# A change to a kernel

A Trainium2 kernel in Tile for eight cores. Each change is traced through the code before it is run; then its result is given, and at the end why.

## The inputs

From the reference program:

~~~python
kernel_name = 'mk_macaron_d1_jaxref_r8_fc11b5'
_drawn_inputs = setup_float32
def setup_float32(seed: int=0):
    np.random.seed(seed)
    _w = jnp.asarray
    def _L0_attn_setup():
        import math
        import jax, jax.numpy as jnp
        import numpy as np
        EMBED_DIM = 128
        NUM_HEADS = 16
        HEAD_DIM = EMBED_DIM // NUM_HEADS
        def _xavier(key, fan_in, fan_out):
            lim = math.sqrt(6.0 / (fan_in + fan_out))
            return jax.random.uniform(key, (fan_out, fan_in), jnp.float32, -lim, lim)
        key = jax.random.key(0)
        kx, kq, kk, kv, ko = jax.random.split(key, 5)
        B, L = (4, 256)
        x = jax.random.normal(kx, (B, L, EMBED_DIM), jnp.float32)
        return {'x': x, 'wq': _xavier(kq, EMBED_DIM, EMBED_DIM), 'bq': jnp.zeros((EMBED_DIM,), jnp.float32), 'wk': _xavier(kk, EMBED_DIM, EMBED_DIM), 'bk': jnp.zeros((EMBED_DIM,), jnp.float32), 'wv': _xavier(kv, EMBED_DIM, EMBED_DIM), 'bv': jnp.zeros((EMBED_DIM,), jnp.float32), 'wo': _xavier(ko, EMBED_DIM, EMBED_DIM), 'bo': jnp.zeros((EMBED_DIM,), jnp.float32)}
    _L0_attn_in = _L0_attn_setup()
    def _L0_ffn_setup():
        import jax, jax.numpy as jnp
        import numpy as np
        EMB = 128
        FF = 4 * EMB
        def _ternary(w):
            scale = jnp.maximum(jnp.mean(jnp.abs(w)), 1e-08)
            w_t = jnp.clip(jnp.round(w / scale), -1.0, 1.0)
            return w + jax.lax.stop_gradient(w_t - w)
        key = jax.random.key(0)
        kx, k1, k2, kb1, kb2 = jax.random.split(key, 5)
        x = jax.random.normal(kx, (4, 256, EMB), dtype=jnp.float32)
        lim1 = 1.0 / np.sqrt(EMB)
        lim2 = 1.0 / np.sqrt(FF)
        W1 = jax.random.uniform(k1, (FF, EMB), jnp.float32, -lim1, lim1)
        b1 = jax.random.uniform(kb1, (FF,), jnp.float32, -lim1, lim1)
        W2 = jax.random.uniform(k2, (EMB, FF), jnp.float32, -lim2, lim2)
        b2 = jax.random.uniform(kb2, (EMB,), jnp.float32, -lim2, lim2)
        return {'x': x, 'W1': W1, 'b1': b1, 'W2': W2, 'b2': b2}
    _L0_ffn_in = _L0_ffn_setup()
    _d = {'L0_attn_x': _L0_attn_in['x'], 'L0_attn_wq': _L0_attn_in['wq'], 'L0_attn_bq': _L0_attn_in['bq'], 'L0_attn_wk': _L0_attn_in['wk'], 'L0_attn_bk': _L0_attn_in['bk'], 'L0_attn_wv': _L0_attn_in['wv'], 'L0_attn_bv': _L0_attn_in['bv'], 'L0_attn_wo': _L0_attn_in['wo'], 'L0_attn_bo': _L0_attn_in['bo'], 'L0_ffn_W1': _L0_ffn_in['W1'], 'L0_ffn_b1': _L0_ffn_in['b1'], 'L0_ffn_W2': _L0_ffn_in['W2'], 'L0_ffn_b2': _L0_ffn_in['b2']}
    _x0 = _d['L0_attn_x']
    _d['L0_attn_x'] = jax.random.normal(jax.random.fold_in(jax.random.key(0), 1), (16, 512, 128), dtype=_x0.dtype)
    del _x0
    return _d
def setup_float32(seed=0):
    import zlib
    import numpy as np
    out = dict(_drawn_inputs(seed))
    spreads = {'L0_attn_bq': (0.0, 0.8),
     'L0_attn_bk': (0.0, 2.0),
     'L0_attn_bv': (0.0, 0.8),
     'L0_attn_bo': (0.0, 2.0)}
    factors = {'L0_attn_wq': 8.0,
     'L0_attn_wk': 8.0,
     'L0_attn_wv': 8.0,
     'L0_attn_wo': 8.0,
     'L0_ffn_b1': 8.0,
     'L0_ffn_b2': 64.0}
    for name, (base, spread) in spreads.items():
        noise = np.random.default_rng([zlib.crc32(name.encode()), seed]).standard_normal(out[name].shape)
        drawn = base * np.exp(spread * noise) if base else spread * noise
        out[name] = jnp.asarray(drawn.astype(out[name].dtype))
    for name, factor in factors.items():
        out[name] = (out[name] * factor).astype(out[name].dtype)
    return out
def setup_inputs():
    return {k: jnp.asarray(v).astype(jnp.bfloat16) for k, v in setup_float32(0).items()}
~~~

## The kernel

This version passes the check below.

~~~python
import concourse.bass as bass
import concourse.tile as tile
from concourse import mybir
from concourse.masks import make_identity
F32 = mybir.dt.float32
F16 = mybir.dt.float16
U32 = mybir.dt.uint32
I32 = mybir.dt.int32
U16 = mybir.dt.uint16
BF16 = mybir.dt.bfloat16
ALU = mybir.AluOpType
ACT = mybir.ActivationFunctionType
AX = mybir.AxisListType
MS = 64.0
SHIFT = 70.0
ZMAX = 1e33
def input_shard_spec():
    return {"L0_attn_x": (("core_a", "core_b", "hbm"), None, None)}
def kernel(tc, ins, outs):
    nc = tc.nc
    x, out = ins["L0_attn_x"], outs[0]
    NB = x.shape[0]
    E = mybir.EngineType
    with (
        tc.tile_pool(name="const", bufs=1) as cp,
        tc.tile_pool(name="work", bufs=2) as wp,
        tc.tile_pool(name="pp", bufs=7) as pp,
        tc.tile_pool(name="psS", bufs=2, space=bass.MemoryType.PSUM) as psS,
        tc.tile_pool(name="psM", bufs=3, space=bass.MemoryType.PSUM) as psM,
        tc.manual_schedule(engines={E.PE, E.Activation, E.DVE, E.Pool}),
    ):
        xin = [cp.tile([128, 4, 128], BF16, name=f"xin{b}") for b in range(NB)]
        xv = [x[b].rearrange("(p c) d -> p c d", c=4) for b in range(NB)]
        w1 = cp.tile([128, 4, 128], BF16, name="w1")
        w2 = cp.tile([128, 512], BF16, name="w2")
        wl = {n: cp.tile([128, 128], BF16, name=n) for n in ("wq", "wk", "wv", "wo")}
        b1b = cp.tile([128, 4], BF16, name="b1b")
        b2b = cp.tile([128, 128], BF16, name="b2b")
        bob = cp.tile([128, 128], BF16, name="bob")
        brow = cp.tile([1, 1, 128], BF16, name="brow")
        bvc = cp.tile([128, 1], BF16, name="bvc")
        nc.scalar.dma_start(out=w1[:], in_=ins["L0_ffn_W1"].rearrange("(p c) d -> p c d", c=4))
        nc.sync.dma_start(out=xin[0][:], in_=xv[0])
        nc.sync.dma_start(out=w2[:], in_=ins["L0_ffn_W2"][:, :])
        nc.scalar.preload_act_table_set("gelu_and_others")
        nc.scalar.dma_start(out=xin[1][:], in_=xv[1])
        nc.sync.dma_start(out=b1b[:], in_=ins["L0_ffn_b1"].rearrange("(p c) -> p c", c=4))
        nc.sync.dma_start(out=b2b[:], in_=ins["L0_ffn_b2"][:].partition_broadcast(128))
        for n in ("wk", "wq", "wv", "wo"):
            nc.sync.dma_start(out=wl[n][:], in_=ins["L0_attn_" + n][:, :])
        nc.sync.dma_start(out=brow[:, 0, :], in_=ins["L0_attn_bq"].rearrange("(o e) -> o e", o=1))
        nc.sync.dma_start(out=bvc[:], in_=ins["L0_attn_bv"].rearrange("(e o) -> e o", o=1))
        nc.sync.dma_start(out=bob[:], in_=ins["L0_attn_bo"][:].partition_broadcast(128))
        wz = cp.tile([128, 512], BF16, name="wz")
        nc.vector.memset(wz[:].bitcast(U32), 0)
        def warm(n, pool=psM):
            pw = pool.tile([128, 512], F32, tag="A" if pool is psM else "S", name="pw")
            for _ in range(n):
                nc.tensor.matmul(out=pw[:], lhsT=wz[:, 0:128], rhs=wz[:], start=True, stop=True)
        idb = cp.tile([128, 128], BF16, name="idb")
        make_identity(nc, idb[:])
        nhalf = cp.tile([128, 4], F32, name="nhalf")
        nc.gpsimd.memset(nhalf[:], -0.5)
        wqk = cp.tile([128, 2, 2, 8, 16], BF16, name="wqk")
        nc.vector.memset(wqk[:].rearrange("p a g j i -> p (a g j i)").bitcast(U32), 0)
        nmax = []
        for i in range(2):
            t = cp.tile([128, 2, 16, 16], BF16, name=f"nmax{i}")
            nc.vector.memset(t[:].rearrange("p a h i -> p (a h i)").bitcast(U32), 0)
            nmax.append(t)
        onesf = cp.tile([128, 128], F32, name="onesf")
        nc.vector.memset(onesf[:], 1.0 / 65536.0)
        c256 = cp.tile([128, 128], BF16, name="c256")
        nc.vector.memset(c256[:], 1.0 / 256.0)
        c128 = cp.tile([128, 128], BF16, name="c128")
        nc.vector.memset(c128[:], 1.0 / 128.0)
        browp = cp.tile([1, 3, 16, 16], F16, name="browp")
        nc.vector.memset(browp[:].rearrange("p a h i -> p (a h i)").bitcast(U32), 0)
        idh = cp.tile([128, 128], F16, name="idh")
        nc.gpsimd.tensor_copy(out=idh[:], in_=idb[:])
        vx = cp.tile([128, NB * 16, 4, 9], F16, name="vx")
        nc.gpsimd.memset(vx[:, :, :, 8:9], 1.0)
        kt = []
        for b in range(NB):
            t = cp.tile([128, 4, 16, 16], F16, name=f"kt{b}")
            nc.gpsimd.memset(t[:].rearrange("p c h i -> p (c h i)").bitcast(U32), 0)
            kt.append(t)
        negm = cp.tile([128, 1], F16, name="negm")
        nc.gpsimd.memset(negm[:], -1.0 / 512.0)
        def stats(st, xs, c):
            nc.vector.bn_stats(out=st[:, c, :], in_=xs[:, c, :])
        def rstd(mv, st, rs, c0, n):
            for c in range(c0, c0 + n):
                nc.vector.bn_aggr(out=mv[:, c, :], in_=st[:, c, :])
            nc.vector.tensor_scalar(out=rs[:, c0 : c0 + n], in0=mv[:, c0 : c0 + n, 1], scalar1=1e-5, scalar2=None, op0=ALU.add)
            nc.gpsimd.tensor_tensor(out=rs[:, c0 : c0 + n], in0=rs[:, c0 : c0 + n], in1=nhalf[:, :n], op=ALU.pow)
        def ln_tiles(n, tag):
            return [wp.tile([128, n, k] if k else [128, n], F32, tag=f"{tag}{nm}", name=nm) for nm, k in (("st", 6), ("mv", 2), ("rs", 0))]
        def ln_stats(xs, n, tag):
            st, mv, rs = ln_tiles(n, tag)
            for c0 in range(0, n, 2):
                stats(st, xs, c0)
                stats(st, xs, c0 + 1)
                rstd(mv, st, rs, c0, 2)
            return mv, rs
        def normalize(xs, n, tag, mv, rs, eng):
            xn = wp.tile([128, n, 128], F16, tag=tag + "xn", name="xn")
            for c in range(n):
                eng.tensor_scalar(out=xn[:, c, :], in0=xs[:, c, :], scalar1=mv[:, c, 0:1], scalar2=rs[:, c : c + 1],
                                  op0=ALU.subtract, op1=ALU.mult)
            return xn
        def turn(xn, n):
            ptt = psM.tile([128, n, 128], F16, tag="A", name="ptt")
            for c in range(n):
                nc.tensor.transpose(ptt[:, c, :], xn[:, c, :], idh[:])
            return ptt
        def ln_apply(xs, n, tag, mv, rs, xT=None):
            ptt = turn(normalize(xs, n, tag, mv, rs, nc.vector), n)
            if xT is None:
                xT = cp.tile([128, n, 128], F16, name=tag + "xT")
            nc.vector.tensor_copy(out=xT[:], in_=ptt[:])
            return xT
        def begin_hidden(n):
            return [begin_pair(n, c0) for c0 in (0, 2)]
        def begin_pair(n, c0):
            pair = psS.tile([128, 2, 512 if n > 2 else n * 128], F32, tag="S", name="ph")
            ph = pair[:, :, : n * 128]
            w = 1 if n > 2 else 2
            for c in range(0, 2, w):
                nc.tensor.matmul(out=ph[:, c : c + w, :], lhsT=b1T[:], rhs=idb[0:4, c0 + c : c0 + c + w].unsqueeze(2).to_broadcast([4, w, n * 128]),
                                 start=True, stop=False)
            return ph
        def hidden(xT, n, tag, phs=None):
            hs = wp.tile([128, 4, n, 128], F16, tag=tag + "h", name="hs")
            for c0 in (0, 2):
                yield hidden_pair(xT, n, hs, c0, phs[c0 // 2] if phs else begin_pair(n, c0))
        def hidden_pair(xT, n, hs, c0, ph=None):
            biased = ph is not None
            if not biased:
                pair = psS.tile([128, 2, 512 if n > 2 else n * 128], F32, tag="S", name="ph")
                ph = pair[:, :, : n * 128]
            for c in range(2):
                nc.tensor.matmul(out=ph[:, c, :], lhsT=w1T[:, c0 + c, :], rhs=xT.rearrange("p n t -> p (n t)"), start=not biased, stop=(not biased or c == 1 or n > 2))
            if biased:
                nc.scalar.activation(out=hs[:, c0 : c0 + 2].rearrange("p c n t -> p c (n t)"), in_=ph, func=ACT.Gelu)
            else:
                for c in range(2):
                    nc.scalar.activation(out=hs[:, c0 + c].rearrange("p n t -> p (n t)"), in_=ph[:, c, :], func=ACT.Gelu, bias=b1f[:, c0 + c : c0 + c + 1])
            return hs
        def hidden_b(xT, n, tag):
            hs = wp.tile([128, 4, n, 128], F16, tag=tag + "h", name="hs")
            for c0 in (0, 2):
                yield hidden_pair(xT, n, hs, c0)
        def all_of(gen):
            r = None
            for r in gen:
                pass
            return r
        def project_out(hs, n, py, resid):
            nc.tensor.matmul(out=py[:], lhsT=c256[:], rhs=b2b[:].unsqueeze(1).to_broadcast([128, n, 128]), start=True, stop=False)
            if resid is not None:
                nc.tensor.matmul(out=py[:], lhsT=idb[:], rhs=resid, start=False, stop=False)
            yield
            for c in range(4):
                for t in range(n):
                    nc.tensor.matmul(out=py[:, t, :], lhsT=hs[:, c, t, :], rhs=w2T[:, c, :], start=False, stop=(c == 3 and t == n - 1))
                yield
        wsum = cp.tile([128, 2], F32, name="wsum")
        thr = cp.tile([128, 2], F32, name="thr")
        nthr = cp.tile([128, 2], F32, name="nthr")
        def tern_sum(w, i, name):
            junk = cp.tile([128, 512], BF16, name=name + "j")
            nc.scalar.activation(out=junk[:], in_=w, func=ACT.Abs, accum_out=wsum[:, i : i + 1])
            pm = psM.tile([128, 512], F32, tag="A", name="pm")
            nc.tensor.matmul(out=pm[:, 0:1], lhsT=onesf[:], rhs=wsum[:, i : i + 1], start=True, stop=True)
            return pm
        def tern_cut(w, i, val, name, pm, between=None):
            nc.vector.tensor_scalar(out=thr[:, i : i + 1], in0=pm[:, 0:1], scalar1=1e-8, scalar2=0.5, op0=ALU.max, op1=ALU.mult)
            nc.vector.tensor_scalar(out=nthr[:, i : i + 1], in0=thr[:, i : i + 1], scalar1=-1.0, scalar2=None, op0=ALU.mult)
            pos = cp.tile([128, 512], BF16, name=name + "p")
            nc.vector.tensor_scalar(out=pos[:], in0=w, scalar1=thr[:, i : i + 1], scalar2=val, op0=ALU.is_gt, op1=ALU.mult)
            if between is not None:
                between()
            neg = cp.tile([128, 512], BF16, name=name + "n")
            nc.vector.tensor_scalar(out=neg[:], in0=w, scalar1=nthr[:, i : i + 1], scalar2=val, op0=ALU.is_lt, op1=ALU.mult)
            t = cp.tile([128, 512], BF16, name=name + "t")
            nc.vector.tensor_tensor(out=t[:], in0=pos[:], in1=neg[:], op=ALU.subtract)
            return t
        w1f = w1[:].rearrange("p c d -> p (c d)")
        warm(7)
        mv0, rs0 = ln_stats(xin[0], 4, "l10")
        pm1 = tern_sum(w1f, 0, "t1")
        warm(2)
        pm2 = tern_sum(w2[:], 1, "t2")
        warm(3)
        b1f = cp.tile([128, 4], F32, name="b1f")
        nc.gpsimd.tensor_copy(out=b1f[:], in_=b1b[:])
        xn0 = wp.tile([128, 4, 128], F16, tag="l10xn", name="xn")
        nmr = cp.tile([128, 4], F32, name="nmr")
        def apply0(c0):
            nc.vector.scalar_tensor_tensor(out=nmr[:, c0 : c0 + 2], in0=mv0[:, c0 : c0 + 2, 0], scalar=-1.0, in1=rs0[:, c0 : c0 + 2], op0=ALU.mult, op1=ALU.mult)
            for c in range(c0, c0 + 2):
                nc.scalar.activation(out=xn0[:, c, :], in_=xin[0][:, c, :], func=ACT.Identity, scale=rs0[:, c : c + 1], bias=nmr[:, c : c + 1])
        st1, mv1, rs1 = ln_tiles(4, "l11")
        stats(st1, xin[1], 0)
        stats(st1, xin[1], 1)
        apply0(0)
        stats(st1, xin[1], 2)
        stats(st1, xin[1], 3)
        t1 = tern_cut(w1f, 0, 1.0, "t1", pm1, lambda: apply0(2))
        w1T = cp.tile([128, 4, 128], F16, name="w1T")
        pt = psM.tile([128, 4, 128], BF16, tag="A", name="pt1")
        for c in range(4):
            nc.tensor.transpose(pt[:, c, :], t1[:, c * 128 : (c + 1) * 128], idb[:])
        nc.scalar.copy(out=w1T[:], in_=pt[:])
        ptt = turn(xn0, 4)
        xT1 = [cp.tile([128, 4, 128], F16, name=f"l1{b}xT") for b in range(NB)]
        nc.vector.tensor_copy(out=xT1[0][:], in_=ptt[:])
        rstd(mv1, st1, rs1, 0, 4)
        ids = cp.tile([128, 128], BF16, name="ids")
        nc.gpsimd.tensor_scalar(out=ids[:], in0=idb[:], scalar1=1.0 / MS, scalar2=0.0, op0=ALU.mult, op1=ALU.add)
        one1 = cp.tile([1, 1], F16, name="one1")
        nc.gpsimd.memset(one1[:], 1.0)
        nc.gpsimd.memset(browp[:, 1, :, 8:9], MS)
        nc.gpsimd.memset(browp[:, 2, :, 8:9], -SHIFT / MS)
        nc.gpsimd.tensor_scalar(out=browp[:, 0, :, 0:8], in0=brow[:, 0, :].rearrange("p (h i) -> p h i", h=16),
                                scalar1=0.25, scalar2=0.0, op0=ALU.mult, op1=ALU.add)
        bvb = cp.tile([128, 128], BF16, name="bvb")
        nc.gpsimd.tensor_copy(out=bvb[:], in_=bvc[:].to_broadcast([128, 128]))
        hs0 = all_of(hidden_b(xT1[0][:], 4, "f"))
        t2 = tern_cut(w2[:], 1, 0.5, "t2", pm2)
        p3 = psM.tile([128, 4, 128], BF16, tag="A", name="pt3")
        for i, n in enumerate(("wq", "wk", "wv", "wo")):
            nc.tensor.transpose(p3[:, i, :], wl[n][:], idb[:])
        py0 = psM.tile([128, 4, 128], F32, tag="po", bufs=1, name="py0")
        out0 = project_out(hs0, 4, py0, xin[0][:])
        next(out0)
        w2T = cp.tile([128, 4, 128], F16, name="w2T")
        pt = psM.tile([128, 4, 128], BF16, tag="A", name="pt2")
        t2v = t2[:].rearrange("d (p c) -> d c p", c=4)
        for c in range(4):
            nc.tensor.transpose(pt[:, c, :], t2v[:, c, :], idb[:])
        xn1 = wp.tile([128, 4, 128], F16, tag="l11xn", name="xn")
        def apply1(c0):
            for c in range(c0, c0 + 2):
                nc.vector.tensor_scalar(out=xn1[:, c, :], in0=xin[1][:, c, :], scalar1=mv1[:, c, 0:1], scalar2=rs1[:, c : c + 1], op0=ALU.subtract, op1=ALU.mult)
        apply1(0)
        nc.vector.tensor_copy(out=w2T[:], in_=pt[:])
        apply1(2)
        next(out0)
        next(out0)
        ptt = turn(xn1, 4)
        nc.vector.tensor_copy(out=xT1[1][:], in_=ptt[:])
        next(out0)
        next(out0)
        hs1 = all_of(hidden_b(xT1[1][:], 4, "f"))
        pb = psM.tile([128, 512], F32, tag="A", name="pb")
        for i in range(3):
            for g in range(2):
                nc.tensor.matmul(out=pb[:, i * 2 + g : i * 2 + g + 1], lhsT=browp[:, i, g * 8 : g * 8 + 8, :].rearrange("p j i -> p (j i)"),
                                 rhs=one1[:], start=True, stop=True)
        ptb = psM.tile([4, 128], BF16, tag="A", name="ptb")
        nc.tensor.transpose(ptb[:], b1b[:], idb[:])
        b1T = cp.tile([4, 128], BF16, name="b1T")
        mv, rs = ln_stats(py0, 4, "l20")
        for i in range(2):
            nc.vector.tensor_scalar(
                out=wqk[:, i, :, :, 0:8],
                in0=p3[:, i, :].rearrange("p (g j i) -> p g j i", g=2, j=8),
                scalar1=0.25 if i == 0 else 1.0, scalar2=None, op0=ALU.mult,
            )
        wkvo = cp.tile([128, 3, 128], BF16, name="wkvo")
        nc.vector.tensor_copy(out=wkvo[:], in_=p3[:, 1:4, :])
        bqk = cp.tile([128, 6], F32, name="bqk")
        nc.vector.tensor_copy(out=bqk[:], in_=pb[:, 0:6])
        mask = cp.tile([128, 8], F32, name="mask")
        nc.vector.tensor_reduce(out=mask[:], in_=idb[:].rearrange("p (j i) -> p j i", j=8), axis=AX.X, op=ALU.add)
        nc.vector.tensor_copy(out=b1T[:], in_=ptb[:])
        nc.scalar.preload_act_table_set("exp_and_others")
        xn = normalize(py0, 4, "l20", mv, rs, nc.vector)
        x1 = [cp.tile([128, 4, 128], F32, name=f"x1_{b}") for b in range(NB)]
        nc.scalar.copy(out=x1[0][:], in_=py0[:])
        py1 = psM.tile([128, 4, 128], F32, tag="A", name="py1")
        all_of(project_out(hs1, 4, py1, xin[1][:]))
        nc.scalar.copy(out=x1[1][:], in_=py1[:])
        kT = [cp.tile([128, 2, 512], F16, name=f"k{b}") for b in range(NB)]
        kBD = cp.tile([128, NB * 16, 512], F16, name="kBD")
        kS = cp.tile([128, NB * 16, 64], F16, name="kS")
        qA = cp.tile([128, NB * 2, 512], F16, name="qA")
        xTs = [cp.tile([128, 4, 128], F16, name=f"xT2{b}") for b in range(NB)]
        xTc = [cp.tile([128, 4, 128], F16, name=f"xTc{b}") for b in range(NB)]
        def center(b, xn, nxh=None):
            pm = psM.tile([128, 512], F32, tag="A", name="pmean")
            for c in range(4):
                nc.tensor.matmul(out=pm[:, 0:1], lhsT=xn[:, c, :], rhs=negm[:], start=(c == 0), stop=(c == 3))
            if nxh is not None:
                nc.vector.tensor_copy(out=nxh[:], in_=pm[:, 0:1])
            nxb = wp.tile([128, 1], F32, tag="nxb", name="nxb")
            nc.vector.tensor_copy(out=nxb[:], in_=pm[:, 0:1])
            return nxb
        def project(b, i, g, on_act):
            dst = (qA[:, 2 * b + g, :], kT[b][:, g, :])[i]
            src = (xTs, xTc)[i][b]
            pq = psM.tile([128, 512], F32, tag="A", name="pq")
            nc.tensor.matmul(out=pq[:], lhsT=wqk[:, i, g].rearrange("p j i -> p (j i)"),
                             rhs=src[:].rearrange("p n t -> p (n t)"), start=True, stop=True)
            bias = bqk[:, i * 2 + g : i * 2 + g + 1]
            if on_act:
                nc.scalar.activation(out=dst, in_=pq[:], func=ACT.Identity, bias=bias)
            else:
                nc.vector.tensor_scalar(out=dst, in0=pq[:], scalar1=bias, scalar2=None, op0=ALU.add)
        def spread(b, h, eng):
            eng.tensor_scalar(out=kBD[:, 16 * b + h, :], in0=kT[b][:, h // 8, :], scalar1=mask[:, h % 8 : h % 8 + 1], scalar2=0.0, op0=ALU.mult, op1=ALU.add)
        def begin_rows(nxh):
            pk = psM.tile([128, 4, 128], F32, tag="A", name="pk")
            nc.tensor.matmul(out=pk[:], lhsT=nxh[:].to_broadcast([128, 128]), rhs=wkvo[:, 0, :].unsqueeze(1).to_broadcast([128, 4, 128]),
                             start=True, stop=False)
            return pk
        def key_rows(b, pk=None):
            src = xTs[b] if pk is not None else xTc[b]
            first = pk is None
            if first:
                pk = psM.tile([128, 4, 128], F32, tag="A", name="pk")
            for c in range(4):
                nc.tensor.matmul(out=pk[:, c, :], lhsT=src[:, c, :], rhs=wkvo[:, 0, :], start=first, stop=first or c == 3)
            return pk[:].rearrange("p c (h i) -> p c h i", h=16)
        def key_squares(b, sq, src, gs, on_act):
            hs_ = slice(8 * gs[0], 8 * gs[-1] + 8)
            if on_act:
                nc.scalar.activation(out=sq[:, :, hs_, :], in_=src[:, :, hs_, :], func=ACT.Square)
                nc.scalar.copy(out=kt[b][:, :, hs_, 0:8], in_=src[:, :, hs_, :])
            else:
                nc.vector.tensor_copy(out=kt[b][:, :, hs_, 0:8], in_=src[:, :, hs_, :])
                nc.gpsimd.tensor_tensor(out=sq[:, :, hs_, :], in0=kt[b][:, :, hs_, 0:8], in1=kt[b][:, :, hs_, 0:8], op=ALU.mult)
        def select(b, sq, gs):
            nh = 8 * len(gs)
            k = kt[b][:, :, 8 * gs[0] : 8 * gs[0] + nh, :]
            n = wp.tile([128, 4, nh], F32, tag=f"n{nh}", name="n")
            nc.vector.tensor_reduce(out=n[:], in_=sq[:, :, 8 * gs[0] : 8 * gs[0] + nh, :], axis=AX.X, op=ALU.add)
            yield
            m = wp.tile([128, 2, nh], U16, tag=f"m{nh}", name="m")
            nc.vector.tensor_tensor(out=m[:], in0=n[:, 2:4], in1=n[:, 0:2], op=ALU.is_gt)
            n2 = wp.tile([128, 2, nh], F32, tag=f"n2{nh}", name="n2")
            nc.vector.tensor_tensor(out=n2[:], in0=n[:, 2:4], in1=n[:, 0:2], op=ALU.max)
            nc.vector.copy_predicated(out=k[:, 0:2, :, 0:8], mask=m[:].unsqueeze(3).to_broadcast([128, 2, nh, 8]), data=k[:, 2:4, :, 0:8])
            yield
            m2 = wp.tile([128, nh], U16, tag=f"m2{nh}", name="m2")
            nc.vector.tensor_tensor(out=m2[:], in0=n2[:, 1], in1=n2[:, 0], op=ALU.is_gt)
            nc.vector.copy_predicated(out=k[:, 0, :, 0:8], mask=m2[:].unsqueeze(2).to_broadcast([128, nh, 8]), data=k[:, 1, :, 0:8])
            yield
            ptt = psM.tile([128, len(gs), 128], F16, tag="A", name="pks")
            for i in range(len(gs)):
                nc.tensor.transpose(ptt[:, i, :], k[:, 0, 8 * i : 8 * i + 8, :].rearrange("p j i -> p (j i)"), idh[:])
            nc.vector.tensor_copy(out=ks[b][:, gs[0] : gs[0] + len(gs), :], in_=ptt[:].rearrange("p g (k o) -> p g k o", o=2)[:, :, :, 0])
            yield
        ks = [cp.tile([128, 2, 64], F16, name=f"ks{b}") for b in range(NB)]
        ready = set()
        def spread_s(b, h, eng):
            ready.add((b, h))
            eng.tensor_scalar(out=kS[:, 16 * b + h, :], in0=ks[b][:, h // 8, :], scalar1=mask[:, h % 8 : h % 8 + 1], scalar2=0.0, op0=ALU.mult, op1=ALU.add)
        def values(b, on_act):
            pv = psM.tile([128, 4, 128], F32, tag="A", name="pv")
            for c in range(4):
                nc.tensor.matmul(out=pv[:, c, :], lhsT=xTs[b][:, c, :], rhs=wkvo[:, 1, :], start=True, stop=True)
            for c in range(4):
                src = pv[:, c].rearrange("p (h i) -> p h i", h=16)
                dst = vx[:, 16 * b : 16 * b + 16, c, 0:8]
                if on_act:
                    nc.scalar.copy(out=dst, in_=src)
                else:
                    nc.vector.tensor_copy(out=dst, in_=src)
        units = [(0, 0, 2), (0, 2, 2), (1, 0, 2), (1, 2, 1), (1, 3, 1)]
        LAST = units[-1]
        items = [(u, tuple(range(h, h + 2 // u[2]))) for u in units for h in range(0, 16, 2 // u[2])]
        qBt, pos_, Ps = {}, {}, {}
        x2 = {u: cp.tile([128, u[2], 128], F32, name=f"x2{i}") for i, u in enumerate(units)}
        xT3t = [cp.tile([128, 4, 128], F16, name=f"xT3{b}") for b in range(NB)]
        xT3 = {(b, c0, n): xT3t[b][:, c0 : c0 + n, :] for b, c0, n in units}
        zmax = cp.tile([128, len(units)], F32, name="zmax")
        def search(u, h, w):
            b, c0, n = u
            nm = nmax[units.index(u) % 2]
            for qc in range(n):
                c = c0 + qc
                pa = psM.tile([128, w, 64], F32, tag="A", name="pa")
                nc.tensor.matmul(out=pa[:], lhsT=qA[:, 2 * b + h // 8, c * 128 : c * 128 + 128], rhs=kS[:, 16 * b + h : 16 * b + h + w, :], start=True, stop=True)
                nc.vector.tensor_reduce(out=nm[:, qc, h : h + w, 8], in_=pa[:], axis=AX.X, op=ALU.max, negate=True)
        def shifted(u, g, heads):
            b, c0, n = u
            nm = nmax[units.index(u) % 2]
            pq = psM.tile([128, n * 128], F32, tag="A", name="pqB")
            for qc in range(n):
                nc.tensor.matmul(out=pq[:, qc * 128 : qc * 128 + 128], lhsT=nm[:, qc, 8 * g : 8 * g + 8, :].rearrange("p j i -> p (j i)"),
                                 rhs=ids[:], start=True, stop=True)
            t = wp.tile([128, n * 128], F16, tag="qB", bufs=4, name="qB")
            nc.vector.scalar_tensor_tensor(out=t[:], in0=pq[:], scalar=bqk[:, 4 + g : 5 + g], in1=qA[:, 2 * b + g, c0 * 128 : (c0 + n) * 128],
                                           op0=ALU.add, op1=ALU.add)
            for h in heads:
                qBt[u, h] = t
        def scores(u, hs_):
            b, c0, n = u
            s = psS.tile([128, len(hs_), 4, n * 128], F32, tag="S", name="s")
            for i, h in enumerate(hs_):
                for kc in range(4):
                    nc.tensor.matmul(out=s[:, i, kc, :], lhsT=kBD[:, 16 * b + h, kc * 128 : kc * 128 + 128], rhs=qBt[u, h][:], start=True, stop=True)
            P = pp.tile([128, len(hs_), 4, n * 128], BF16, tag="P", name="P")
            nc.scalar.activation(out=P[:], in_=s[:], func=ACT.Exp)
            for i, h in enumerate(hs_):
                Ps[u, h] = P[:, i]
        def weigh(u, hs_):
            b, c0, n = u
            if hs_[0] == 0:
                pos_[u] = psM.tile([128, n, 16, 9], F32, tag="po", bufs=1, name="po")
            for h in hs_:
                for qc in range(n):
                    for kc in range(4):
                        nc.tensor.matmul(out=pos_[u][:, qc, h, :], lhsT=Ps[u, h][:, kc, qc * 128 : qc * 128 + 128],
                                         rhs=vx[:, 16 * b + h, kc, :], start=(kc == 0), stop=(kc == 3))
        def finish(u, po, check, lnt=None):
            b, c0, n = u
            i = units.index(u)
            rz = wp.tile([128, n, 16], F32, tag="rz" if lnt is None else "rzl", name="rz")
            nc.vector.reciprocal(out=rz[:], in_=po[:, :, :, 8])
            on = wp.tile([128, n, 16, 8], F16, tag="on" if lnt is None else "onl", name="on")
            nc.vector.tensor_tensor(out=on[:], in0=po[:, :, :, 0:8], in1=rz[:].unsqueeze(3).to_broadcast([128, n, 16, 8]), op=ALU.mult)
            if check:
                nc.vector.tensor_reduce(out=zmax[:, i : i + 1], in_=po[:, :, :, 8], axis=AX.XY, op=ALU.max)
            yield
            if i < 2:
                yield
            ptt = psM.tile([128, n, 128], F16, tag="A", name="pot")
            for qc in range(n):
                nc.tensor.transpose(ptt[:, qc, :], on[:, qc].rearrange("p h i -> p (h i)"), idh[:])
            oT = wp.tile([128, n, 128], F16, tag="oT" if lnt is None else "oTl", name="oT")
            nc.vector.tensor_copy(out=oT[:], in_=ptt[:])
            yield
            pz = psM.tile([128, n, 128], F32, tag="A", name="pz")
            for qc in range(n):
                nc.tensor.matmul(out=pz[:, qc, :], lhsT=oT[:, qc, :], rhs=wkvo[:, 2, :], start=True, stop=True)
            nc.vector.tensor_tensor(out=x2[u][:], in0=pz[:], in1=x1[b][:, c0 : c0 + n, :], op=ALU.add)
            if lnt is None:
                yield
            st, mv, rs = lnt or ln_tiles(n, "l3")
            for c in range(n):
                stats(st, x2[u], c)
            rstd(mv, st, rs, 0, n)
            yield
            if lnt is None:
                if i < 2:
                    yield
                    yield
                yield
                yield from apply3(u, mv, rs)
        def apply3(u, mv, rs):
            xn = normalize(x2[u], u[2], "l3", mv, rs, nc.vector)
            yield
            if units.index(u) < 3:
                yield
            ptt = turn(xn, u[2])
            nc.vector.tensor_copy(out=xT3[u], in_=ptt[:])
        def prepare(b, xn):
            ptt = turn(xn, 4)
            nc.vector.tensor_copy(out=xTs[b][:], in_=ptt[:])
            yield
            nxb = center(b, xn)
            yield
            nc.vector.tensor_scalar(out=xTc[b][:], in0=xTs[b][:], scalar1=nxb[:, 0:1], scalar2=None, op0=ALU.add)
            yield
            sq = wp.tile([128, 4, 16, 8], F32, tag="sq", name="sq")
            key_squares(b, sq, key_rows(b), (0, 1), False)
            yield
            project(b, 1, 0, False)
            yield
            later = list(range(16))
            def key():
                if later:
                    spread(b, later.pop(0), nc.gpsimd)
            t = select(b, sq, (0, 1))
            next(t)
            key()
            yield
            project(b, 1, 1, True)
            key()
            yield
            next(t)
            next(t)
            key()
            yield
            key()
            yield
            next(t)
            key()
            yield
            project(b, 0, 0, False)
            for h in range(4):
                spread_s(b, h, nc.gpsimd)
            yield
            for h in range(4, 8):
                spread_s(b, h, nc.gpsimd)
            key()
            yield
            key()
            yield
            project(b, 0, 1, False)
            key()
            yield
            small = list(range(8, 16))
            while small or later:
                for h in small[:2]:
                    spread_s(b, h, nc.gpsimd)
                del small[:2]
                key()
                yield
                if len(later) == 5:
                    values(b, False)
        nm2 = cp.tile([128, 4, 8, 16], BF16, name="nm2")
        nc.gpsimd.memset(nm2[:].rearrange("p c h i -> p (c h i)").bitcast(U32), 0)
        def redo(us, lnt):
            pall = cp.tile([128, NB * 16, 4, 9], F32, name="pall")
            qs = cp.tile([128, 512], F16, name="qs")
            qc_ = cp.tile([128, 512], F16, name="qc_")
            kc_ = cp.tile([128, 512], F16, name="kc_")
            vc = cp.tile([128, 4, 9], F16, name="vc")
            mx = cp.tile([128, 4], BF16, name="mx")
            Pr = cp.tile([128, 4, 512], BF16, name="Pr")
            bs = sorted({u[0] for u in us})
            with tc.For_i(2 * bs[0], 2 * bs[-1] + 2, 1) as bg:
                nc.vector.tensor_copy(out=qc_[:], in_=qA[:, bass.ds(bg, 1), :].rearrange("p o k -> p (o k)"))
                with tc.For_i(0, 8, 1) as j:
                    nc.vector.tensor_copy(out=kc_[:], in_=kBD[:, bass.ds(bg * 8 + j, 1), :].rearrange("p o k -> p (o k)"))
                    for qc in range(4):
                        pa = psM.tile([128, 512], F32, tag="A", name="ra")
                        nc.tensor.matmul(out=pa[:], lhsT=qc_[:, qc * 128 : qc * 128 + 128], rhs=kc_[:], start=True, stop=True)
                        nc.vector.tensor_reduce(out=mx[:, qc : qc + 1], in_=pa[:], axis=AX.X, op=ALU.max, negate=True)
                    nc.vector.tensor_copy(out=nm2[:, :, bass.ds(j, 1), 8], in_=mx[:].unsqueeze(2))
                pq = psM.tile([128, 512], F32, tag="A", name="rqB")
                for qc in range(4):
                    nc.tensor.matmul(out=pq[:, qc * 128 : qc * 128 + 128], lhsT=nm2[:, qc].rearrange("p j i -> p (j i)"),
                                     rhs=ids[:], start=True, stop=True)
                nc.vector.tensor_tensor(out=qs[:], in0=pq[:], in1=qc_[:], op=ALU.add)
                with tc.For_i(0, 8, 1) as j:
                    nc.vector.tensor_copy(out=kc_[:], in_=kBD[:, bass.ds(bg * 8 + j, 1), :].rearrange("p o k -> p (o k)"))
                    nc.vector.tensor_copy(out=vc[:], in_=vx[:, bass.ds(bg * 8 + j, 1), :, :].rearrange("p o c i -> p (o c) i"))
                    for half in range(2):
                        s = psS.tile([128, 2, 512], F32, tag="S", name="rs")
                        for i in range(2):
                            kc = half * 2 + i
                            nc.tensor.matmul(out=s[:, i, :], lhsT=kc_[:, kc * 128 : kc * 128 + 128], rhs=qs[:], start=True, stop=True)
                        nc.scalar.activation(out=Pr[:, half * 2 : half * 2 + 2, :], in_=s[:], func=ACT.Exp)
                    po = psM.tile([128, 4, 9], F32, tag="A", name="rpo")
                    for qc in range(4):
                        for kc in range(4):
                            nc.tensor.matmul(out=po[:, qc, :], lhsT=Pr[:, kc, qc * 128 : qc * 128 + 128], rhs=vc[:, kc, :],
                                             start=(kc == 0), stop=(kc == 3))
                    nc.vector.tensor_copy(out=pall[:, bass.ds(bg * 8 + j, 1), :, :].rearrange("p o c i -> p (o c) i"), in_=po[:])
            for b, c0, n in us:
                all_of(finish((b, c0, n), pall[:, 16 * b : 16 * b + 16, c0 : c0 + n, :].rearrange("p h c i -> p c h i"), False, lnt))
        def flagged(i, n):
            big = wp.tile([128, n], F32, tag=f"big{i}", name="big")
            nc.vector.tensor_scalar(out=big[:], in0=zmax[:, i : i + n], scalar1=ZMAX, scalar2=None, op0=ALU.is_gt)
            yield
            pf = psM.tile([128, 512], F32, tag="A", name="pf")
            nc.tensor.matmul(out=pf[0:1, 0:n], lhsT=one_col[:], rhs=big[:], start=True, stop=True)
            flag = wp.tile([1, 1], I32, tag=f"flag{i}", name="flag")
            nc.vector.tensor_reduce(out=flag[:], in_=pf[0:1, 0:n], axis=AX.X, op=ALU.max)
            flags[i] = flag
            yield
        flags = {}
        def guard(flag, us, table, lnt=None):
            v = nc.values_load(flag[0:1, 0:1], skip_runtime_bounds_check_because="only compared with zero")
            with tc.If(v > 0, preferred_fallthrough_block=False):
                redo(us, lnt)
                nc.scalar.preload_act_table_set(table)
        one_col = cp.tile([128, 1], F32, name="one_col")
        nc.gpsimd.memset(one_col[:], 1.0)
        ptt = turn(xn, 4)
        nxh = cp.tile([128, 1], F16, name="nxh")
        nxb = center(0, xn, nxh)
        pk = begin_rows(nxh)
        warm(1, psS)
        nc.vector.tensor_copy(out=xTs[0][:], in_=ptt[:])
        nc.vector.tensor_scalar(out=xTc[0][:], in0=xTs[0][:], scalar1=nxb[:, 0:1], scalar2=None, op0=ALU.add)
        st, mv, rs = ln_tiles(4, "l21")
        for c in range(4):
            stats(st, x1[1], c)
        sq0 = wp.tile([128, 4, 16, 8], F32, tag="sq", name="sq")
        src = key_rows(0, pk)
        key_squares(0, sq0, src, (0,), True)
        project(0, 0, 0, True)
        project(0, 1, 0, True)
        key_squares(0, sq0, src, (1,), True)
        warm(4, psS)
        sel = select(0, sq0, (0,))
        next(sel)
        next(sel)
        next(sel)
        rstd(mv, st, rs, 0, 4)
        next(sel)
        project(0, 1, 1, True)
        project(0, 0, 1, True)
        spread_s(0, 0, nc.vector)
        spread_s(0, 1, nc.vector)
        plan = []
        for u, hs_ in [(units[0], range(8, 16))] + [(u, range(g * 8, g * 8 + 8)) for u in units[1:] for g in range(2)]:
            w = 4
            for h in hs_[::w]:
                plan.append((search, (u, h, w), w * u[2] // 2))
            plan.append((shifted, (u, hs_[0] // 8, hs_), 0))
        nxt = 8
        def ahead():
            nonlocal nxt
            fn, args, n = plan.pop(0)
            fn(*args)
            nxt += n
        def target(k):
            return k + 11
        search(units[0], 0, 2)
        values(0, True)
        warm(1, psS)
        spread(0, 0, nc.vector)
        for h in range(2, 8):
            spread_s(0, h, nc.vector if h < 4 else nc.gpsimd)
        shifted(units[0], 0, (0, 1))
        spread(0, 1, nc.vector)
        search(units[0], 2, 2)
        for h in range(2, 8):
            spread(0, h, nc.gpsimd)
        xn = wp.tile([128, 4, 128], F16, tag="l21xn", name="xn")
        def apply2(c0):
            for c in range(c0, c0 + 2):
                nc.gpsimd.tensor_scalar(out=xn[:, c, :], in0=x1[1][:, c, :], scalar1=mv[:, c, 0:1], scalar2=rs[:, c : c + 1], op0=ALU.subtract, op1=ALU.mult)
        apply2(0)
        sel = select(0, sq0, (1,))
        def steps(n):
            for _ in range(n):
                next(sel)
        wob = cp.tile([128, 128], F32, name="wob")
        def constant():
            pz = psM.tile([128, 128], F32, tag="A", name="pz")
            nc.tensor.matmul(out=pz[:], lhsT=c128[:], rhs=bob[:], start=True, stop=False)
            nc.tensor.matmul(out=pz[:], lhsT=bvb[:], rhs=wkvo[:, 2, :], start=False, stop=True)
            nc.scalar.copy(out=wob[:], in_=pz[:])
        start = {
            7: [constant],
            0: [lambda: shifted(units[0], 0, (2, 3)), lambda: steps(1)],
            1: [lambda: search(units[0], 4, 4)],
            2: [lambda: shifted(units[0], 0, range(4, 8)), lambda: steps(2)],
            4: [lambda: steps(1)],
        }
        background = [prepare(1, xn)]
        ov = out.rearrange("(r b) (p c) d -> b p r c d", b=NB, c=4)
        def mine(b, c0, n, py, us):
            m = cp.tile([128, n, 128], BF16, name=f"mine{b}{c0}")
            for u in us:
                part = slice(u[1] - c0, u[1] - c0 + u[2])
                nc.vector.tensor_tensor(out=m[:, part, :], in0=py[:, part, :], in1=x2[u][:], op=ALU.add)
            return b, c0, n, m
        def send(b, c0, n, m):
            every = cp.tile([128, 8, n * 128], BF16, name=f"every{b}{c0}")
            with tc.collective(replica_groups=[list(range(8))], shared_outs=[every[:]], sems=1) as cc:
                (recv,) = cc.sems
                cc.remote_dma_broadcast_einops(every[:], m[:].rearrange("p n d -> p (n d)"), remote_sem=recv, repeat="R p f -> S p R f")
                cc.wait_inc(recv, 16, acquire=[every[:]])
            nc.sync.dma_start(out=ov[b][:, :, c0 : c0 + n, :], in_=every[:].rearrange("p r (c d) -> p r c d", c=n))
        def second(t):
            f = flagged(0, 2)
            yield
            next(f)
            next(t)
            yield
            next(f)
            for _ in t:
                yield
            warm(2)
            guard(flags[0], units[:2], "exp_and_others")
            nc.scalar.preload_act_table_set("gelu_and_others")
            py = psM.tile([128, 4, 128], F32, tag="A", name="py")
            h = hidden(xT3t[0][:], 4, "f")
            o = project_out(next(h), 4, py, None)
            next(h)
            nc.scalar.preload_act_table_set("exp_and_others")
            for _ in range(3):
                next(o)
            yield
            next(o)
            next(o)
            m = mine(0, 0, 4, py, units[:2])
            yield
            yield
            send(*m)
        def third(t):
            f = flagged(2, 2)
            next(f)
            next(t)
            yield
            next(f)
            for _ in t:
                yield
        waiting = []
        hold = 0
        for k, (u, h) in enumerate(items):
            scores(u, h)
            waiting.append((u, h))
            for f in start.get(k, ()):
                f()
            if k == 8:
                for b in range(NB):
                    nc.gpsimd.tensor_tensor(out=x1[b][:], in0=x1[b][:], in1=wob[:].unsqueeze(1).to_broadcast([128, 4, 128]), op=ALU.add)
            if k == 4:
                for h in range(8, 16):
                    spread_s(0, h, nc.vector if h < 12 else nc.gpsimd)
                apply2(2)
                for h in range(10, 16):
                    spread(0, h, nc.gpsimd)
            if k in (5, 6):
                spread(0, k + 3, nc.vector)
            if k > 4 and plan and nxt <= target(k):
                fn, (u2, h2, w2), n2 = plan[0]
                if fn is shifted or (u2[0], h2 + w2 - 1) in ready:
                    ahead()
            for t in background[:2] if k > 7 else ():
                try:
                    next(t)
                except StopIteration:
                    background.remove(t)
            if hold:
                hold -= 1
                continue
            for _ in range(1 + (k % 2 == 0 or k > 56)):
                if len(waiting) > 2:
                    pu, ph = waiting.pop(0)
                    weigh(pu, ph)
                    if ph[-1] == 15:
                        t = finish(pu, pos_[pu], True)
                        next(t)
                        background.insert(0, second(t) if pu == units[1] else third(t) if pu == units[3] else t)
                        hold = 2
                        break
        for t in background:
            all_of(t)
        nc.scalar.preload_act_table_set("gelu_and_others")
        guard(flags[2], units[2:4], "gelu_and_others")
        warm(1)
        weigh(*waiting[0])
        weigh(*waiting[1])
        lnt = ln_tiles(1, "l4")
        t = finish(LAST, pos_[LAST], True, lnt)
        next(t)
        hs = wp.tile([128, 4, 3, 128], F16, tag="f2h", name="hs")
        hidden_pair(xT3t[1][:, 0:3, :], 3, hs, 0)
        ph = begin_pair(3, 2)
        next(t)
        hidden_pair(xT3t[1][:, 0:3, :], 3, hs, 2, ph)
        f = flagged(4, 1)
        next(f)
        next(t)
        next(f)
        py = psM.tile([128, 3, 128], F32, tag="po", bufs=1, name="py")
        o = project_out(hs, 3, py, None)
        for _ in range(3):
            next(o)
        warm(1)
        all_of(o)
        warm(1)
        guard(flags[4], [LAST], "gelu_and_others", lnt)
        phs = begin_hidden(1)
        every = cp.tile([128, 8, 2, 128], BF16, name="every12")
        every0 = cp.tile([128, 8, 256], BF16, name="every10")
        with tc.collective(replica_groups=[list(range(8))], shared_outs=[every0[:], every[:]], sems=3) as cc:
            last = apply3(LAST, *lnt[1:])
            next(last)
            m = mine(1, 0, 2, py[:, 0:2, :], units[2:3])[3]
            cc.remote_dma_broadcast_einops(every0[:], m[:].rearrange("p n d -> p (n d)"), remote_sem=cc.sems[0], repeat="R p f -> S p R f")
            all_of(last)
            m = mine(1, 2, 1, py[:, 2:3, :], units[3:4])[3]
            cc.remote_dma_broadcast_einops(every[:, :, 0, :], m[:, 0, :], remote_sem=cc.sems[1], repeat="R p f -> S p R f")
            hs = all_of(hidden(xT3[LAST], 1, "f3", phs))
            py = psM.tile([128, 1, 128], F32, tag="A", name="py")
            all_of(project_out(hs, 1, py, None))
            m = mine(1, 3, 1, py, [LAST])[3]
            cc.remote_dma_broadcast_einops(every[:, :, 1, :], m[:, 0, :], remote_sem=cc.sems[2], repeat="R p f -> S p R f")
            cc.wait_inc(cc.sems[0], 16, acquire=[every0[:]])
            nc.sync.dma_start(out=ov[1][:, :, 0:2, :], in_=every0[:].rearrange("p r (c d) -> p r c d", c=2))
            cc.wait_inc(cc.sems[1], 16, acquire=[every[:, :, 0, :]])
            cc.wait_inc(cc.sems[2], 16, acquire=[every[:, :, 1, :]])
        nc.sync.dma_start(out=ov[1][:, :, 2:4, :], in_=every[:])
~~~

## The check

Each version is built for the chip and then run in the instruction-level simulator with its race detector on. The run must end, and the outputs must be finite and agree with the reference within bounds. A version can fail by a data race, a semaphore race, a deadlock, NaN or inf, wrong values, a read of memory that it has not written, or a refusal by the build. The simulator fills memory that was never written with NaN and refuses most reads of bytes that still belong to an earlier tile. Tile gives a tile its slot at its first write; tiles of one tag take their slots in the order in which the code first writes them, while other ready work may be reordered; a deadlock over slots is found when the kernel is built.

## Change 1, to the kernel above

~~~diff
--- before.py
+++ after.py
@@ -24,7 +24,7 @@
     with (
         tc.tile_pool(name="const", bufs=1) as cp,
         tc.tile_pool(name="work", bufs=2) as wp,
-        tc.tile_pool(name="pp", bufs=7) as pp,
+        tc.tile_pool(name="pp", bufs=14) as pp,
         tc.tile_pool(name="psS", bufs=2, space=bass.MemoryType.PSUM) as psS,
         tc.tile_pool(name="psM", bufs=3, space=bass.MemoryType.PSUM) as psM,
         tc.manual_schedule(engines={E.PE, E.Activation, E.DVE, E.Pool}),
@@ -426,7 +426,7 @@
             if check:
                 nc.vector.tensor_reduce(out=zmax[:, i : i + 1], in_=po[:, :, :, 8], axis=AX.XY, op=ALU.max)
             yield
-            if i < 2:
+            if i < 1:
                 yield
             ptt = psM.tile([128, n, 128], F16, tag="A", name="pot")
             for qc in range(n):
@@ -446,7 +446,7 @@
             rstd(mv, st, rs, 0, n)
             yield
             if lnt is None:
-                if i < 2:
+                if i < 1:
                     yield
                     yield
                 yield
@@ -454,7 +454,7 @@
         def apply3(u, mv, rs):
             xn = normalize(x2[u], u[2], "l3", mv, rs, nc.vector)
             yield
-            if units.index(u) < 3:
+            if units.index(u) in (0, 2):
                 yield
             ptt = turn(xn, u[2])
             nc.vector.tensor_copy(out=xT3[u], in_=ptt[:])
@@ -696,6 +696,8 @@
             next(f)
             for _ in t:
                 yield
+        def lag(k):
+            return 2 + min(max(k - 8, 0) // 4, 5) if k < 33 else max(2, 7 - (k - 33))
         waiting = []
         hold = 0
         for k, (u, h) in enumerate(items):
@@ -726,8 +728,8 @@
             if hold:
                 hold -= 1
                 continue
-            for _ in range(1 + (k % 2 == 0 or k > 56)):
-                if len(waiting) > 2:
+            for _ in range(1 + (k % 2 == 0 or k > 32)):
+                if len(waiting) > lag(k):
                     pu, ph = waiting.pop(0)
                     weigh(pu, ph)
                     if ph[-1] == 15:
@@ -738,6 +740,8 @@
                         break
         for t in background:
             all_of(t)
+        while len(waiting) > 2:
+            weigh(*waiting.pop(0))
         nc.scalar.preload_act_table_set("gelu_and_others")
         guard(flags[2], units[2:4], "gelu_and_others")
         warm(1)
~~~

### Trace

1. Hunks in order.
 - `pp` bufs 7 to 14: tag "P" ring, SBUF only.
 - `finish`: first `if i < 2: yield` becomes `i < 1`; unit 1 transposes `on` one step sooner. Touches "A" banks, `on`, `oT`.
 - `finish`: second `i < 2` becomes `i < 1`; two yields fewer for unit 1 before `apply3`.
 - `apply3`: extra yield for indices 0, 2 instead of 0, 1, 2.
 - new `lag(k)`: integer function only.
 - weigh loop: two trips for `k > 32`, threshold `lag(k)` instead of 2. Touches `waiting`, "P", "po".
 - after the loop: drains `waiting` to 2.

2. Space. A P tile is `[128, len(hs_), 4, n * 128]` BF16: 1·4·256·2 = 2048 bytes for n=2, and 2·4·128·2 = 2048 for n=1. The ring grows from 14336 to 28672 bytes. With NB=2 the rest, per partition:
 - const inputs and small weights about 5952; `wz` through `negm` 13632; ternary tiles through `x1` 18176; `kT` 4096, `kBD` 32768, `kS` 4096, `qA` 4096 and the rest to `wob`, 57440 together; `redo` tiles 11904; `mine`/`every` 18432. Sum 125536.
 - work, doubled where bufs=2: statistics 1920, `xn` tags 9216, hidden tags 16384, `sq` 4096, `qB` 2048, the others about 5376. Sum 39040.
 - Total 125536 + 39040 + 28672 = 193248 bytes. The Trainium skill's SBUF page gives about 208 KiB usable, 212992 bytes. Margin is about 19 KiB. `redo` is traced three times, but its tiles repeat their names. The names act as tags here: `nmax0` and `nmax1`, both held in variable `t` of a bufs=1 pool, must stay live together. So `redo` counts once. It fits.

3. Weigh schedule. Items: 16 + 16 + 16 + 8 + 8 = 64, k = 0..63. `lag` is 2 through k=11, 3 for 12–15, 4 for 16–19, 5 for 20–23, 6 for 24–27, 7 for 28–33, then 6, 5, 4, 3, and 2 from k=38.
 - k=2 weighs item 0; k=11 weighs item 9. k=12 holds 3 and weighs none; 13–15 weigh 10–12. k=16 none; 17, 18, 19 weigh 13, 14, 15. Unit 0 ends at k=19 and hold=2.
 - k=20, 21 skip, waiting 6. k=22: 7, weighs 16, 17. k=23: 18. k=24 none; 25–27: 19–21. k=28 none; 29–32: 22–25, waiting 7.
 - k=33: 8, weighs 26. k=34: 27, 28. k=35: 29, 30. k=36: item 31, unit 1 ends, break, waiting 5.
 - k=37, 38 skip, 7. k=39: 8, weighs 32, 33. k=40: 34, 35; 41: 36, 37; 42: 38, 39; 43: 40, 41; then one each, item 47 at k=49, unit 2 ends.
 - k=52: 48, 49; 53: 50, 51; then one each, item 55 at k=57, unit 3 ends. k=60: 56, 57; 61: 58, 59; 62: 60; 63: 61. Items 62, 63 remain.

4. Could the P ring deadlock? `scores(u, h)` allocates before that trip's weighs. The largest number of unweighed P tiles including the new one is 8 (k=29 to 34 and k=39). Fourteen slots exist, so the Exp for item k needs only item k-14's weighs, all emitted earlier on PE. The same 8 would exceed the former 7; the first hunk pays for it.

5. Does the tail match? After k=63 `waiting` has exactly two entries, so the new `while` runs zero times and no head 15 is weighed without its `finish`. `weigh(*waiting[0])` and `[1]` take heads 12–13 and 14–15 of LAST, and `finish(LAST, ...)` follows. Closed by the count.

6. "po", bufs=1. Unit 1's first weigh (k=22) needs unit 0's tile free. `finish` reads `po` in `reciprocal`, `tensor_tensor` and `tensor_reduce`, all before its first yield, and that `next(t)` is at k=19. Unit 2's first weigh at 39 follows unit 1's `next(t)` at 36; 52 follows 49; 60 follows 57. Each matmul group closes before the next opens in the bank, so `start=(kc == 0)`, which clears the bank's bits by the PSUM page of the Trainium skill, destroys no open sum. Later groups overwrite disjoint columns.

7. Does `second` find unit 0 finished? Unit 0's generator is stepped from k=20: extra yield 20, `pot` 21, `pz` 22, stats 23, yields 24, 25, 26, normalize 27, yield 28, `turn` and `xT3` copy 29. `prepare` takes 23 calls from k=8 and ends at k=30. `background[:2]` covers both. At k=36 `second` enters an empty list.

8. Unit 1 under the reduced yields: k=37 creates `f`; 38 reads `zmax[:, 0:2]` (both columns written at 19 and 36) and does `pot`; 39 `pf` and flag, `pz`; 40 stats and `rstd`; 41 yield; 42 normalize; 43 `turn`, copy to `xT3`, then `guard`, `hidden`, three `next(o)`; 44 the rest and `mine`; 46 `send`. `normalize` still follows `rstd`, and `turn` still follows `normalize`, in emission; the dependencies are data dependencies that Tile tracks. Missing yields only cost stalls.

9. PSUM "A", 3 slots. `py` of `second` is held from k=43 to `mine` at 44. Between them other work runs: `weigh` uses "po", `scores` uses "S", and any `search`/`shifted` tile is consumed within its own call. Two slots remain for them, and every release is emitted before the tile that needs it. At k=43 the `If` block meets four live P tiles and unit 2's half-filled "po"; `redo` uses only "A" and "S" and new const tiles, so it needs none of those held slots.

10. Activation tables: Gelu of `second` at k=43 sits between the two preloads in one call; the next Exp is scores(44), after `preload_act_table_set("exp_and_others")`. The order survives.

11. Unit 2: steps 50–56, index 2 keeps its yield, ended at 56. Unit 3 in `third`: 58 reads `zmax[:, 2:4]` (written 49, 57) and does `pot`; 59 flag and `pz`; 60 stats; 61 yield; 62 normalize; 63 `turn`. So `flags[2]` and `xT3t[1][:, 0:3, :]` exist before `guard(flags[2], ...)` and `hidden_pair(..., 3, ...)`. `send` at 46 lies before unit 2's `rstd`, and its buffers are unshared.

12. Do score inputs move? `plan`, `target`, `prepare` and `qBt` depend only on k and on `ready`, none of them on `waiting`. Values for b=1 are written at call 18, k=25, long before the first unit 2 weigh at 39. The "qB" ring is read by `scores` alone, untouched by the lag.

13. Weighing: no fault was met. Values are computed by the same arithmetic in the same accumulation order. The riskiest new access is the P tile kept alive for up to eight items; `tc.tile_pool(name="pp", bufs=14)` closes it, and the space sum leaves about 19 KiB. The forecast is a pass.

Verdict before the run: it passes the check (chance of passing: 93 in 100).

### Result

The version passed the check.

## Why change 1 passed

A near version deadlocked:

~~~text
concourse.bass_interp.DeadlockException: Deadlock detected!
Tile oT_1747 (needed by I-1647, BassTileConditionalBlock from kernel.py::571) is waiting for a slot of tag 'oT' (without tag= or offset=, a tile's tag is its name) of pool 'work' (bufs=2); only 1 of that tag's slots is held (by oT_1631), but this control-flow block can't start until as many are free as its body uses.
If the tiles on a line above must be live at the same time, raise bufs= for their tag or give some of them another tag.
Core 0, ins I-1799, InstLoadActFuncSet from kernel.py::676 deadlocked waiting for instruction I-1647, BassTileConditionalBlock from kernel.py::571 to start in instruction I-1799
[cut]
~~~

From that version to this one:

~~~diff
--- before.py
+++ after.py
@@ -427,5 +427,5 @@
                 nc.vector.tensor_reduce(out=zmax[:, i : i + 1], in_=po[:, :, :, 8], axis=AX.XY, op=ALU.max)
             yield
-            if i < 2:
+            if i < 1:
                 yield
             ptt = psM.tile([128, n, 128], F16, tag="A", name="pot")
@@ -447,5 +447,5 @@
             yield
             if lnt is None:
-                if i < 2:
+                if i < 1:
                     yield
                     yield
@@ -455,5 +455,5 @@
             xn = normalize(x2[u], u[2], "l3", mv, rs, nc.vector)
             yield
-            if units.index(u) < 3:
+            if units.index(u) in (0, 2):
                 yield
             ptt = turn(xn, u[2])
@@ -698,5 +698,5 @@
                 yield
         def lag(k):
-            return 2 + min(max(k - 8, 0) // 3, 8) if k < 34 else max(2, 10 - (k - 34) * 2 // 3)
+            return 2 + min(max(k - 8, 0) // 4, 5) if k < 33 else max(2, 7 - (k - 33))
         waiting = []
         hold = 0
@@ -729,5 +729,5 @@
                 hold -= 1
                 continue
-            for _ in range(1 + (k % 2 == 0 or k > 40)):
+            for _ in range(1 + (k % 2 == 0 or k > 32)):
                 if len(waiting) > lag(k):
                     pu, ph = waiting.pop(0)
~~~

The block in the message is the `If` in `second`: counted back from the hunk headers, line 676 is the `nc.scalar.preload_act_table_set("gelu_and_others")` right after its guard. `guard(flags[0], units[:2], "exp_and_others")` runs `redo`, whose two `finish` calls need both slots of tag `oT` (`work`, bufs=2). The message states the rule: a control-flow block cannot start until as many slots are free as its body uses.

By hand trace, unit 1's weighing in the near version ends at k=39. The extra yields then put the guard eleven trips later, at k=50. Unit 2's weighing ends at k=49, so at k=50 its generator, first in `background`, writes its `oT`. Its reader, the `pz` matmul, comes only at k=51, behind the block. That tile is `oT_1631`, since `pz` had read unit 1's own `oT` at k=43 and unit 0's earlier: one slot is held, the block needs two, and its release lies after the block.

Here `lag` and `k > 32` end unit 1 at k=36, and the `i < 1` and `in (0, 2)` lines leave seven trips, so the guard is at k=43. Unit 2's `oT` is written at k=50, as before. Unit 1's own `oT` was read by `pz` at k=39, so both slots can be free.

The starting kernel also had the long yields. Its constant threshold of 2 ended unit 1 at k=33, which put the guard at k=44, before unit 2 finished at k=49.

On a chip. No chip run of this version is shown, and a pass in the simulator leaves that open.

The trace in hindsight. The forecast was right. Steps 3 and 8 decided it: unit 1 ends at k=36 and the guard comes at k=43, while step 11 puts unit 2's first later step at k=50.

Step 9 is false: "`redo` uses only "A" and "S" and new const tiles". It calls `finish` for each unit, which also takes `rz`, `on`, `oT`, `l3` statistics and `l3xn` from `work`; the two `oT` fill both slots. This was the real risk, so the block was closed for a wrong reason.

Step 8's "Missing yields only cost stalls" is too broad. The number of yields also sets the trip in which the `If` is emitted, and that place decides whether its slots can be free.

Step 2's "statistics 1920" is 1728 with the same padding, giving 193056 bytes in all; the space still fits.

The pass settles the P ring and slot doubts for the build and the simulator only.

To carry over. When a change shifts when a conditional block is emitted, list every pool tag its body takes, nested helpers included, and check that the tiles of those tags that its body does not use, written before the block and last read after it, leave it as many slots as its body uses.
